# A change to a kernel

A Trainium2 kernel in raw Bass. Each change is traced through the code before it is run; then its result is given, and at the end why.

## The inputs

From the reference program:

~~~python
kernel_name = 'mk_prb_d1_jaxref_r8_17d34e'
~~~

The reference program's inputs, by name, type and shape:

~~~text
L0_attn_hidden_states: float32 [1, 1024, 256]
L0_attn_Wq: float32 [256, 256]
L0_attn_Wk: float32 [256, 256]
L0_attn_Wv: float32 [256, 256]
L0_attn_Wo: float32 [256, 256]
L0_attn_splat_positions: float32 [16, 8, 16]
L0_attn_splat_directions: float32 [16, 8, 16]
L0_attn_splat_log_scales: float32 [16, 8]
L0_attn_splat_log_amplitudes: float32 [16, 8]
L0_attn_directional_strength: float32 []
L0_attn_position_sensitivity: float32 []
L0_attn_gsa_strength: float32 []
L0_ffn_input_ids: int32 [4, 128]
L0_ffn_gate_w: float32 [16, 256]
L0_ffn_gate_b: float32 [16]
L0_ffn_W1: float32 [16, 176, 256]
L0_ffn_W3: float32 [16, 176, 256]
L0_ffn_W2: float32 [16, 256, 176]
L0_ffn_Ws1: float32 [176, 256]
L0_ffn_Ws3: float32 [176, 256]
L0_ffn_Ws2: float32 [256, 176]
~~~

## The kernel

This version passes the check below. Parts that the changes do not touch are left out, as marked.

~~~python
from contextlib import ExitStack
import concourse.bass as bass
from concourse import mybir
def bass_splat_attention_moe_layer(nc, x, wqkvo, params, w13, w2, ws13, ws2, out):
    f32, bf16, u32 = mybir.dt.float32, mybir.dt.bfloat16, mybir.dt.uint32
    ALU, ACT, AX = mybir.AluOpType, mybir.ActivationFunctionType, mybir.AxisListType
    T, D = x.shape
    P = 128
    NT = T // P
    KD = D // P
    H, NS, HD = 16, 8, 16
    E, I, CAP = 16, 176, 128
    I2 = I // 2
    CH = 512
    NC = T // CH
    TC = CH // P
    GH = 2
    NG = H // GH
    GW = GH * HD
    SPL = 3
    WB, XB, YB = 3, 2, 2
    QB = 3
    RUNS = [(0, 0, 3), (48, 1, 2), (80, 2, 1)]
    KR = HD * 6
    KS = KR + 2
    NEG = -1.0e30
    DUMP = E * CAP
    EPS = 1e-5
    SAFE = 40.0
    SCALE = HD ** -0.5
    xn_d = nc.dram_tensor("xn_scratch", (T, D), f32).ap()
    ids_d = nc.dram_tensor("ids_scratch", (DUMP + 2 * T, 1), u32).ap()
    ye_d = nc.dram_tensor("ye_scratch", (E * CAP, D), f32).ap()
    gap_d = nc.dram_tensor("gap_scratch", (NG, 2, GH, T), bf16).ap()
    ctx = ExitStack()
    with ctx:
        def sb(name, shape, dt):
            return ctx.enter_context(nc.sbuf_tensor(name, shape, dt))
        def sem(name):
            return ctx.enter_context(nc.semaphore(name))
# ... lines 41 to 53 left out
        rest_ = sb("rest", [P, 2, T], f32)
# ... lines 55 to 67 left out
        w2_sb = late[0:I2, 0:WB * 2 * D].rearrange("p (b c d) -> p b c d", b=WB, c=2)
        oT = rest_
        w13_sb = sb("w13_sb", [P, WB, KD, 2 * I], f32)
        small = sb("small", [P, 800], f32)
# ... lines 72 to 94 left out
        NPRM = 2 * (2 * HD + 2)
# ... lines 96 to 98 left out
        PS, DS, GG = (prm[:, NPRM + n:NPRM + n + 1] for n in range(3))
        gw_sb = prm[:, NPRM + 3:NPRM + 3 + KD * E].rearrange("p (k e) -> p k e", k=KD)
        gb_sb = prm[:, NPRM + 3 + KD * E:].rearrange("p (o e) -> p o e", o=1)
        par = sb("par", [P, 15, 2], f32)
        (IS2, AMP, NSQ, NRM, RN, PD, PP, HI2, BG, BD, C1, C2, AC, BND, TMP) = [par[:, n, :] for n in range(15)]
# ... lines 104 to 114 left out
        vstd = sb("vstd", [P, 2, NT], f32)
        g_last = sb("g_last", [P, NT, E], f32)
        g_flat = w13_sb[:, 0:2, :, :].rearrange("p b k i -> p (b k i)")
        g_ = [g_flat[:, n * P:(n + 1) * P].rearrange("p (n e) -> p n e", e=E) for n in range(11)] + [g_last[:, :, :]]
        ohs = sb("ohs", [P, NT, E], bf16)
        r_ = sb("r_", [P, 16, NT], f32)
        sidx = sb("sidx", [P, 2, NT], u32)
        gidx = sb("gidx", [P, 2, NT], u32)
        pairw = sb("pairw", [P, 2, NT], f32)
        ids_sb = sb("ids_sb", [P, E], u32)
        ps = ctx.enter_context(nc.psum_tensor("ps", [P, 8, CH], f32))
        psb = ps[:, :, :].rearrange("p b n -> p (b n)").bitcast(bf16).rearrange("p (b n) -> p b n", b=8)
        par_in, wqk_in, wvo_in = (sem(n) for n in ("par_in", "wqk_in", "wvo_in"))
        consts, ones_set, ones_in = sem("consts"), sem("ones_set"), sem("ones_in")
        dve_step, pool_step = sem("dve_step"), sem("pool_step")
        x_in = [sem(f"x_in{n}") for n in range(NC)]
        norm_ready, norm_root, var_ready, var_root = sem("norm_ready"), sem("norm_root"), sem("var_ready"), sem("var_root")
        xn_ready, par_exp, gw_ready, gate_dve, gate_act = (sem(n) for n in ("xn_ready", "par_exp", "gw_ready", "gate_dve", "gate_act"))
        ohs_ready, slots_ready, v_done = sem("ohs_ready"), sem("slots_ready"), sem("v_done")
        first_part, squares, features = sem("first_part"), sem("squares"), sem("features")
        part_done = [sem(f"part_done{n}") for n in range(8)]
        pro_full = sem("pro_full")
        xn_out, ids0_out, ids_out, ids_in = sem("xn_out"), sem("ids0_out"), sem("ids_out"), sem("ids_in")
        qk_in = [sem(f"qk_in{n}") for n in range(QB)]
        f_in = [sem(f"f_in{n}") for n in range(2)]
        aux_full, aux_free, half_free = sem("aux_full"), sem("aux_free"), sem("half_free")
        std_ready, std_exp, gsa_ready, gsa_exp = sem("std_ready"), sem("std_exp"), sem("gsa_ready"), sem("gsa_exp")
        acc_full, acc_free = sem("acc_full"), sem("acc_free")
# ... lines 143 to 145 left out
        xe_in = [sem(f"xe_in{n}") for n in range(XB)]
        w_in = [sem(f"w_in{n}") for n in range(WB)]
        th_ready = sem("th_ready")
        ye_out = [sem(f"ye_out{n}") for n in range(YB)]
# ... lines 150 to 159 left out
        PRO = [("xnT", (k, tq)) for tq in range(NC) for k in range(KD)]
# ... lines 161 to 163 left out
        EMPTIES = {"xnT": "act", "par": "dve", "gate": "dve", "proj": "act", "feat": "act", "v": "v", "proj1": "act"}
        PB = 5
        pro_act, pro_dve = sem("pro_act"), sem("pro_dve")
        emptied = []
        for n, (kind, _) in enumerate(PRO):
            who = EMPTIES[kind]
            emptied.append(({"act": pro_act, "dve": pro_dve, "v": v_done}[who], 1 + sum(EMPTIES[k] == who for k, _ in PRO[:n])))
        N_ACT = sum(EMPTIES[k] == "act" for k, _ in PRO)
        N_DVE = sum(EMPTIES[k] == "dve" for k, _ in PRO)
        def emptied_at(task):
            return emptied[PRO.index(task)][1]
        def x_of(at):
            m, n = divmod(at, 4)
            return qk_half[m][:, n, :] if n < 2 else feat[m][:, n - 2, :]
        def part_of(at, part):
            m, n = divmod(at, 4)
            return split[:, n, part, m, :] if n < 2 else split[:, 2 + m, part, n - 2, :]
        def factor(at):
            return C1[:, at // 4:at // 4 + 1] if at % 4 == 2 else 1.0
        def rest_of_x(at):
            return rest_[:, at, :] if at < 2 else x_of(at)
        PAIRS = [(ic, 2 * p) for ic in range(NC) for p in range((ic + 1) * TC // 2)]
        NP = len(PAIRS)
        NU = 2 * NP
        NSLOT = 4 * NP
        max0 = [("max2", (h,)) for h in range(GH)] + [("max", (h, it, 0)) for h in range(GH) for it in range(2, TC)]
        max1 = [("max", (h, it, pc)) for h in range(GH) for it in range(TC, NT) for pc in range(2)]
        def slotted(*lists):
            slots = [[] for _ in range(NSLOT)]
            for entries in lists:
                for at, t in entries:
                    slots[at].append(t)
            return slots
        ROUTE = 8
        def spread_late(tasks, first, last):
            late_slots = [n for n in range(first, last + 1) if n % 4]
            return [(late_slots[len(late_slots) * n // len(tasks)], t) for n, t in enumerate(tasks)]
        def spread(tasks, first, last):
            return [(first + (last + 1 - first) * n // len(tasks), t) for n, t in enumerate(tasks)]
        def chain(steps, count, at):
            return [(at + NSLOT * (n // 4) + 12 * (n // 2 % 2) + slot, (kind, n))
                    for n in range(count) for kind, slot in steps[n % 2]]
        SHARED = ((("sgu", 2), ("shT", 5), ("sy", 6)), (("sgu", 7), ("shT", 9), ("sy", 10)))
        EXPERT = ((("xT", 0), ("gu", 2), ("hT", 5), ("y", 6)), (("xT", 5), ("gu", 7), ("hT", 9), ("y", 10)))
        maxima = spread_late(max0, 0, 6) + [(9, ("shift", 0))] + spread_late(max1, 7, 20) + [(22, ("shift", 1))]
        LATER = 8
        first_rest = [(n // 2, ("pre", t)) for n, t in enumerate(max1[LATER:])] + [(4, ("pre", ("shift", 1)))]
        first_maxima = spread_late(max0, 5, 9) + [(12, ("shift", 0))] + spread_late(max1, 10, 20) + [(22, ("shift", 1))]
        HALF = [(26, ("square", 0)), (28, ("square", 1)), (31, ("p0", 4)), (34, ("p0", 5)),
                (34, ("feat1", (0, 0))), (35, ("feat1", (0, 1))), (38, ("feat1", (1, 0))), (39, ("feat1", (1, 1))),
                (41, ("product", 1)), (42, ("p0", 6)), (43, ("p0", 7)),
                (42, ("rest", 4)), (43, ("rest", 5)), (44, ("p1", 4)), (45, ("p1", 5)), (46, ("third", 4)), (47, ("third", 5)),
                (48, ("rest", 6)), (49, ("rest", 7)), (50, ("p1", 6)), (51, ("p1", 7)), (52, ("third", 6)), (53, ("third", 7))]
        S_ROUTE, S_EXPERT, S_SHARED, S_ADD = (10, 36), 2 * NSLOT, 6 * NSLOT, 6 * NSLOT + 12
        OWN_AT = (0, 3)
        long = HALF + spread([("route", k) for k in range(ROUTE)], *S_ROUTE)
        long += chain(EXPERT, E, S_EXPERT)
        long += chain(SHARED, NT, S_SHARED)
        long += spread([("add", (k, n)) for n in range(NT) for k in range(2)], S_ADD, 7 * NSLOT + 12)
        AT = {t: at for at, t in long}
        PLAN = []
        for g in range(NG):
            lists = [[(11, ("oT", 0))], [(at - g * NSLOT, t) for at, t in long if at // NSLOT == g]]
            if g:
                lists.append([(3, ("oT", 1))])
            else:
                lists.append(first_rest)
            if g < NG - 1:
                lists.append(maxima if g else first_maxima)
            if g == NG // 2:
                lists.append([(14, ("rows", (0, 0))), (18, ("rows", (0, 1)))])
            if g == NG - 1:
                lists.append([(6, ("out", (TC, 0))), (10, ("out", (TC + 2, 0))), (13, ("rows", (1, 0))),
                              (16, ("out", (0, 2))), (19, ("out", (2, 2)))])
            PLAN.append(slotted(*lists))
        END = [("oT", 1), ("rows", (1, 1)), ("out", (TC, 1)), ("out", (TC + 2, 1))]
        PRE0 = max0 + [("shift", 0)]
        PRE1 = max1[0:LATER]
        AB = 3
        FIRST_WEIGHTS = ("product", 1)
        OWN_E = next(e for e in range(E) if AT["xT", e] >= OWN_AT[1] * NSLOT)
        UNBANKED = ("add", "route", "square", "p0", "p1", "rest", "third", "product")
        CUM = 4
        sequence = [(-1, t) for t in PRE0 + PRE1]
        for g in range(NG):
            for slot_tasks in PLAN[g]:
                sequence += [(-1, t[1]) if t[0] == "pre" else (g, t) for t in slot_tasks
                             if t[0] not in UNBANKED or t == ("route", CUM)]
        sequence += [(NG, t) for t in END]
        order_of = {key: n for n, key in enumerate(sequence)}
        assert len(order_of) == len(sequence)
        DONE_BY = [sum(gg <= g for gg, _ in sequence) for g in range(NG)]
        freed = []
        for n, (_, t) in enumerate(sequence):
            by_act = t[0] == "feat1"
            freed.append((half_free if by_act else aux_free, 1 + sum((u[0] == "feat1") == by_act for _, u in sequence[:n])))
        TANH = [t for _, t in sequence if t[0] in ("gu", "sgu")]
        def place(g, task):
            n = order_of[g, task]
            return 5 + n % AB, n + 1, freed[n][1]
        def full_of(task):
            return place(AT[task] // NSLOT, task)[1]
        def free_of(task):
            return place(AT[task] // NSLOT, task)[2]
        def shape_of(ic, jb):
            off = max(0, jb * P - ic * CH)
            return off, jb // TC == ic
        ROWS_QK = [(n, 2 * n + (1 - 2 * n) * step, h) for step in range(3) for n in range(2) for h in range(GH)]
        ROWS_F = [(n, 2 * n + (1 - 2 * n) * step, h, w) for step in range(3) for n in range(2) for h in range(GH)
                  for w in ((0, 1) if n == 0 and step < 2 else (None,))]
        N_QK, N_F = len(ROWS_QK), len(ROWS_F) + 1
        def load_qk_row(eng, g, b, j, done):
            n, run, h = ROWS_QK[j]
            row, part, num = RUNS[run]
            head = g * GH + h
            m, p0 = head * HD // P, head * HD % P
            src = split[p0:p0 + HD, 0, part:part + 1, m, :].to_broadcast((HD, num, T)) if n == 0 else split[p0:p0 + HD, 1, 0:num, m, :]
            eng.dma_start(stage[n][row:row + num * HD, b, h, :], src).then_inc(done, 16)
        def load_feature_row(eng, g, b, j, done):
            if j == N_F - 1:
                eng.dma_start(fq[KR:KS, b, :, :], gap_d[g:g + 1, :, :, :].rearrange("o s h t -> (o s) h t")).then_inc(done, 16)
                return
            side, run, h, w = ROWS_F[j]
            row, part, num = RUNS[run]
            head = g * GH + h
            m, p0 = head * NS // 64, 64 * side + head * NS % 64
            if w is None:
                parts = slice(part, part + 1) if side == 0 else slice(0, num)
                eng.dma_start((fq, fk)[side][row:row + num * HD, b, h, :],
                              split[p0:p0 + NS, 2 + m, parts, :, :].rearrange("p c w t -> p (c w t)")).then_inc(done, 16)
            else:
                eng.dma_start(fq[row + w:row + num * HD:2, b, h, :],
                              split[p0:p0 + NS, 2 + m, part:part + 1, w, :].to_broadcast((NS, num, T))).then_inc(done, 16)
        def shift_rows(eng, g, ic, to):
            eng.wait_ge(aux_free, place(g, ("shift", ic))[2])
            for h in range(GH):
                eng.dma_start(qs[KR:KS, to % QB, h, ic * CH:(ic + 1) * CH],
                              mT[h * 2 * TC:(h + 1) * 2 * TC, ic, :]).then_inc(shift_in[ic], 16)
        def wait_parts(eng, at, step):
            if step == 2:
                eng.wait_ge(part_done[at], 1)
            else:
                eng.wait_ge((first_part, second_part)[step], at + 1)
        @block.gpsimd
        def _(pool):
            steps = [0]
            def link(ins):
                steps[0] += 1
                ins.then_inc(pool_step, 1)
                pool.wait_ge(pool_step, steps[0])
            def select(t, op, fill, base, pattern, mult):
                return nc.gpsimd.affine_select(out=t, in_=t, compare_op=op, fill=fill, base=base,
                                               pattern=pattern, channel_multiplier=mult)
# ... lines 317 to 365 left out
                    pool.dma_start(gap_d[g:g + 1, :, :, :].rearrange("o s h (i t) -> (o s h i) t", t=P),
                                   own_T[:, :]).then_inc(own_out, 16)
                    pool.wait_ge(own_out, (g + 1) * 16)
                    pool.nop(nofuse=True)
            with pool.If(needed > 0):
                own_rows_of(0, QB - 1, 1)
            pool.nop(nofuse=True).then_inc(gaps_ready, 1)
            def gather(e):
                nc.gpsimd.indirect_dma_start(
                    out=xe[:, e % XB, :], out_offset=None, in_=xn_d[:, :],
                    in_offset=bass.IndirectOffsetOnAxis(ap=ids_sb[:, e:e + 1], axis=0)).then_inc(xe_in[e % XB], 16)
            pool.wait_ge(ids0_out, 16)
            pool.wait_ge(slots_ready, 2)
            for k in range(2):
                for n in range(NT):
                    nc.gpsimd.indirect_dma_start(
                        out=ids_d[:, :], out_offset=bass.IndirectOffsetOnAxis(ap=sidx[:, k, n:n + 1], axis=0),
                        in_=tok[:, n:n + 1], in_offset=None).then_inc(ids_out, 16)
            pool.wait_ge(ids_out, 16 * 2 * NT)
            with nc.allow_non_contiguous_dma(reason="2,048 ids"):
                pool.dma_start(ids_sb[:, :], ids_d[0:DUMP, :].rearrange("(e c) o -> c (e o)", c=CAP)).then_inc(ids_in, 16)
            pool.wait_ge(ids_in, 16)
            pool.wait_ge(xn_out, 16)
            pool.wait_ge(pro_full, len(PRO))
            for e in range(E):
                if e == OWN_E:
                    with pool.If(needed > 0):
# ... lines 393 to 395 left out
                if e >= XB:
                    pool.wait_ge(aux_full, full_of(("xT", e - XB)))
                gather(e)
            for b in range(YB):
# ... lines 400 to 407 left out
        def _(sp):
# ... lines 409 to 412 left out
            for w in range(2):
                sp.dma_start(wt[:, w, :, :], w_v[:, w, :, :]).then_inc(wqk_in, 16)
            for w in range(2, 4):
                sp.dma_start(wt[:, w, :, :], w_v[:, w, :, :]).then_inc(wvo_in, 16)
            sp.wait_ge(ones_set, 2)
            for t in (ks, fk):
# ... lines 419 to 425 left out
                    wait_parts(sp, j // 2 % 2, j // 4)
                load_qk_row(sp, 0, 0, j, qk_in[0])
            for j in range(N_F - 1):
                if ROWS_F[j][0:3] in ((0, 0, 0), (0, 1, 0), (0, 2, 0)):
                    for at in (2, 3):
                        wait_parts(sp, at, ROWS_F[j][1])
                load_feature_row(sp, 0, 0, j, f_in[0])
            sp.wait_ge(zeros_out, 16)
            sp.wait_ge(gaps_ready, 1)
            load_feature_row(sp, 0, 0, N_F - 1, f_in[0])
            for j in range(N_QK):
                load_qk_row(sp, 1, 1, j, qk_in[1])
            def expert_in(e):
                up, down = (w13[e, :, :], w2[e, :, :]) if e < E else (ws13, ws2)
                sp.dma_start(w13_sb[:, e % WB, :, :], up.rearrange("(k p) i -> p k i", p=P)).then_inc(w_in[e % WB], 16)
                sp.dma_start(w2_sb[:, e % WB, :, :], down.rearrange("(k p) d -> p k d", p=I2)).then_inc(w_in[e % WB], 16)
            for g in range(NG):
                for at, tasks in enumerate(PLAN[g]):
                    for kind, a in tasks:
                        if kind == "shift":
                            shift_rows(sp, g, a, g + 1)
                        elif kind == "pre" and a[0] == "shift":
                            shift_rows(sp, -1, a[1], 0)
                        elif kind == "y":
                            sp.wait_ge(aux_free, free_of((kind, a)))
                            sp.dma_start(ye_d[a * CAP:(a + 1) * CAP, :], ye[:, a % YB, :]).then_inc(ye_out[a % YB], 16)
                            if a + WB <= E:
                                expert_in(a + WB)
                        elif (kind, a) == FIRST_WEIGHTS:
                            sp.wait_ge(slots_ready, 2)
                            sp.wait_ge(aux_full, full_of(("feat1", (1, 1))))
                            for e in range(WB):
                                expert_in(e)
                    if g and at == 0:
                        sp.wait_ge(gsa_ready, g * NU)
                        if g == OWN_AT[1]:
                            sp.wait_ge(gaps_ready, 2)
                    if g + 1 < NG:
                        if at == 0 and g + 1 == NG // 2:
                            for n in (6, 7):
                                sp.wait_ge(part_done[n], 1)
                        for j in range(2 * at, min(2 * at + 2, N_F)):
                            load_feature_row(sp, g + 1, (g + 1) % 2, j, f_in[(g + 1) % 2])
                    if g + 2 < NG and 0 <= at - 10 < N_QK:
                        if at == 10 and g + 2 == NG // 2:
                            for n in (4, 5):
                                sp.wait_ge(part_done[n], 1)
                        load_qk_row(sp, g + 2, (g + 2) % QB, at - 10, qk_in[(g + 2) % QB])
            for g, n in ((NG - 1, 0), (NG - 1, 2), (NG, TC), (NG, TC + 2)):
                sp.wait_ge(aux_free, place(g, ("out", (n, 2 if n < TC else 1)))[2])
                sp.dma_start(out[n * P:(n + 2) * P, :].rearrange("(n p) d -> p n d", p=P), acc[:, n:n + 2, :]).then_inc(y_out, 16)
            sp.wait_ge(y_out, 16 * 4)
        @block.scalar
        def _(act):
            A = nc.scalar.activation
            act.dma_start(prm[:, :], params).then_inc(par_in, 16)
            act.wait_ge(var_ready, 1)
            A(vstd[:, 1, :], vstd[:, 0, :], ACT.Sqrt).then_inc(var_root, 1)
            act.wait_ge(norm_ready, 1)
            A(NRM, NSQ, ACT.Sqrt).then_inc(norm_root, 1)
            act.wait_ge(par_in, 16)
            A(IS2, LS, ACT.Exp, scale=-2.0)
            A(AMP, LA, ACT.Exp)
            A(EG_, GG, ACT.Exp, scale=-1.0).then_inc(par_exp, 1)
            def from_proj(m, s, tc, b):
                cols = slice(tc * CH, (tc + 1) * CH)
                if m == 0:
                    A(sq[m][:, s, cols], b, ACT.Square).then_inc(squares, 1)
                elif (s, tc) == (0, 0):
                    act.wait_ge(xn_out, 16)
                A(qk_half[m][:, s, cols], b, ACT.Copy).then_inc(pro_act, 1)
            def from_feat(m, tc, w, b, done):
                A(feat[m][:, w, tc * CH:(tc + 1) * CH], b, ACT.Exp if w == 0 else ACT.Tanh,
                  bias=(BG if w == 0 else BD)[:, m:m + 1]).then_inc(done, 1)
            def evacuate(task):
# ... lines 501 to 504 left out
                if kind == "xnT":
                    k, tq = a
                    A(xnT[:, k, tq * CH:(tq + 1) * CH], b, ACT.Copy).then_inc(pro_act, 1)
                elif kind == "proj":
                    from_proj(0, *a, b)
# ... lines 510 to 516 left out
            def part0(at):
                m, n = divmod(at, 4)
                if n == 3:
                    act.wait_ge(features, m + 1)
                elif n < 2:
                    act.wait_ge(pro_act, emptied_at((("proj", "proj1")[m], (n, 1))))
                elif m == 0:
                    act.wait_ge(pro_act, emptied_at(("feat", (1, 0))))
                else:
                    act.wait_ge(half_free, free_of(("feat1", (1, 0))))
                A(part_of(at, 0), x_of(at), ACT.Copy, scale=factor(at)).then_inc(first_part, 1)
            def part1(at):
                act.wait_ge(second_rest, at + 1)
                A(part_of(at, 1), rest_of_x(at), ACT.Copy).then_inc(second_part, 1)
# ... lines 531 to 565 left out
            for g in range(NG):
                for p, (ic, jb) in enumerate(PAIRS):
                    for turn in range(4):
# ... lines 569 to 574 left out
                        for kind, a in PLAN[g][4 * p + turn]:
                            if kind in ("gu", "sgu"):
                                bank, count, _ = place(g, (kind, a))
                                act.wait_ge(aux_full, count)
                                A(th, ps[:, bank, 0:I], ACT.Tanh, scale=0.5).then_inc(th_ready, 1)
                            elif kind == "square":
                                act.wait_ge(pro_act, emptied_at(("proj1", (a, 1))))
                                A(sq[1][:, a, :], qk_half[1][:, a, :], ACT.Square).then_inc(squares, 1)
                            elif kind == "feat1":
                                bank, count, _ = place(g, (kind, a))
                                act.wait_ge(aux_full, count)
                                from_feat(1, *a, ps[:, bank, :], half_free)
                            elif kind == "p0":
# ... lines 588 to 591 left out
        def _(pe):
            M = nc.tensor.matmul
            pe.wait_ge(ident_ready, 1)
            def proj(m, s, tc, b):
                for k in range(KD):
                    last = M(b, wt[:, s, k, m * P:(m + 1) * P], xnT[:, k, tc * CH:(tc + 1) * CH],
                             start=k == 0, stop=k == KD - 1)
                return last
            def features_of(m, tc, w, b):
                cols = slice(tc * CH, (tc + 1) * CH)
                steps = ((1, qk_half[m]), (0, sq[m])) if w == 0 else ((2, qk_half[m]),)
                for n, (row, src) in enumerate(steps):
                    for s in range(2):
                        side = slice(64 * s, 64 * s + 64)
                        last = M(b[side, :], gT[:, m, row, side], src[:, s, cols], start=n == 0, stop=n == len(steps) - 1)
                return last
            def prologue(n):
# ... lines 609 to 623 left out
                elif kind == "gate":
                    pe.wait_ge(par_in, 16)
                    pe.wait_ge(pro_act, KD * NC)
                    for t in range(NT):
                        for k in range(KD):
                            last = M(b[:, t * E:(t + 1) * E], xnT[:, k, t * P:(t + 1) * P], gw_sb[:, k, :],
                                     start=k == 0, stop=k == KD - 1)
                elif kind in ("proj", "proj1"):
                    pe.wait_ge(wqk_in, 32)
                    pe.wait_ge(pro_act, KD * (a[1] + 1))
                    last = proj(0 if kind == "proj" else 1, *a, b)
                elif kind == "feat":
                    pe.wait_ge(pro_dve, 1)
                    pe.wait_ge(squares, 4)
                    pe.wait_ge(pro_act, emptied_at(("proj", (1, 1))))
                    last = features_of(0, *a, b)
                else:
                    pe.wait_ge(wvo_in, 32)
                    for i in range(2):
                        for k in range(KD):
# ... lines 644 to 646 left out
            def aux(g, t, pr):
# ... lines 648 to 652 left out
                if count > AB:
                    pe.wait_ge(*freed[count - 1 - AB])
                if kind == "max2":
                    for it in range(2):
# ... lines 657 to 660 left out
                elif kind == "max":
                    h, it, pc = a
                    n0, n1 = pc * CH, min((it + 1) * P, (pc + 1) * CH)
                    diag = n1 == (it + 1) * P
                    lhs = qs[0:KR, pr, h, it * P:(it + 1) * P]
                    ins = M(b[:, 0:n1 - n0], lhs, ks[0:KR, pr, h, n0:n1], start=True, stop=not diag)
                    if diag:
                        ins = M(b[:, n1 - n0 - P:n1 - n0], ident_b[:, :], mask_n[:, :], start=False, stop=True)
                elif kind == "shift":
                    pe.wait_ge(mhl_ready, (g + 1) * NC + (a + 1))
                    ins = nc.tensor.transpose(psb[0:2 * GH * TC, bank, 0:P],
                                              mhl[:, a, :, :, :].rearrange("p h s c -> p (h s c)"), ident_b[:, :])
                elif kind == "route":
                    pe.wait_ge(ohs_ready, 1)
                    M(b[:, 0:NT * E], upper[:, :], ohs[:, :, :].rearrange("p n e -> p (n e)"), start=True, stop=False)
                    for tl in range(NT - 1):
                        left = NT - 1 - tl
                        ins = M(b[:, (tl + 1) * E:NT * E].rearrange("p (n e) -> p n e", e=E), ones_b[:, :],
                                ohs[:, tl:tl + 1, :].to_broadcast((P, left, E)), start=False, stop=tl == NT - 2)
                elif kind == "feat1":
                    pe.wait_ge(squares, 6)
                    ins = features_of(1, *a, b)
                elif kind == "xT":
                    pe.wait_ge(xe_in[a % XB], (a // XB + 1) * 16)
                    for k in range(KD):
                        ins = nc.tensor.transpose(b[:, k * P:(k + 1) * P], xe[:, a % XB, k * P:(k + 1) * P], ident[:, :])
                elif kind in ("gu", "sgu"):
                    e = a if kind == "gu" else E
                    if kind == "gu":
                        pe.wait_ge(aux_free, free_of(("xT", a)))
                    pe.wait_ge(w_in[e % WB], (e // WB + 1) * 32)
                    for k in range(KD):
                        lhs = xeT[:, k, :] if kind == "gu" else xnT[:, k, a * P:(a + 1) * P]
                        ins = M(b[:, 0:2 * I], lhs, w13_sb[:, e % WB, k, :], start=k == 0, stop=k == KD - 1)
                elif kind in ("hT", "shT"):
                    pe.wait_ge(aux_free, free_of((kind.replace("hT", "gu"), a)))
                    for c in range(2):
                        ins = nc.tensor.transpose(b[0:I2, c * P:(c + 1) * P], hh[:, c * I2:(c + 1) * I2], ident[:, :])
                elif kind in ("y", "sy"):
                    pe.wait_ge(aux_free, free_of((kind.replace("y", "hT"), a)))
                    wb = (a if kind == "y" else E) % WB
                    for c in range(2):
                        ins = M(b[:, 0:D], hT[:, c, :], w2_sb[:, wb, c, :], start=c == 0, stop=c == 1)
                elif kind == "oT":
                    pe.wait_ge(acc_free, g * NC if a == 1 else g * NC + 1)
                    for i in range(TC):
                        ins = nc.tensor.transpose(b[:, i * P:(i + 1) * P], pv_sb[:, i * P:(i + 1) * P], ident[:, :])
                elif kind == "rows":
                    k, tq = a
                    pe.wait_ge(o_ready, NG // 2 * NC if k == 0 else (NG - 1) * NC + tq + 1)
                    for i in range(TC):
                        ins = nc.tensor.transpose(b[:, i * P:(i + 1) * P], o_nat[:, tq * TC + i, k * P:(k + 1) * P], ident[:, :])
                else:
# ... lines 714 to 716 left out
                    for kk in halves:
                        at = NG // 2 if kk == 0 else NG - 1 if tq == 0 else NG
                        pe.wait_ge(aux_free, place(at, ("rows", (kk, tq)))[2])
                    for i in range(2):
                        for kk in halves:
                            ins = M(b[:, i * D:(i + 1) * D], oT[:, kk, (n + i) * P:(n + i + 1) * P], wt[:, 3, kk, :],
                                    start=kk == halves[0], stop=kk == halves[-1])
                ins.then_inc(aux_full, 1)
            def std(g, p, s):
                ic, jb = PAIRS[p]
# ... lines 727 to 740 left out
            def splat(g, p, s):
                ic, jb = PAIRS[p]
                pr = g % 2
                off, _ = shape_of(ic, jb + s)
                pe.wait_ge(std_exp, g * NU + (2 * p + s + 1))
                for h in range(GH):
                    ins = M(ps[:, 1 + 2 * s + h, off:CH], fk[:, pr, h, (jb + s) * P:(jb + s + 1) * P],
                            fq[:, pr, h, ic * CH + off:(ic + 1) * CH], start=False, stop=True,
                            skip_group_check=True)
                ins.then_inc(gsa_ready, 1)
# ... lines 751 to 806 left out
            pe.wait_ge(pro_dve, N_DVE)
            pe.wait_ge(pro_act, N_ACT)
            pe.wait_ge(v_done, NT // 2)
            pe.wait_ge(ones_in, 32)
            std(0, 0, 0)
            std(0, 0, 1)
            for g in range(NG):
                pr = g % 2
                for p in range(NP):
                    def slot(n):
                        for t in PLAN[g][4 * p + n]:
                            if t[0] == "pre":
                                aux(-1, t[1], 0)
                                continue
                            if t[0] in ("max", "max2"):
                                pe.wait_ge(qk_in[(g + 1) % QB], ((g + 1) // QB + 1) * (16 * N_QK))
                            aux(g, t, (g + 1) % QB)
# ... lines 824 to 834 left out
                    for s in range(2):
# ... lines 836 to 841 left out
                        if s == 0:
                            slot(3)
                if g + 1 == OWN_AT[1]:
                    with pe.If(needed > 0):
# ... lines 846 to 852 left out
        def _(dve):
            V = nc.vector
            steps = [0]
            def link(ins):
                steps[0] += 1
                ins.then_inc(dve_step, 1)
                dve.wait_ge(dve_step, steps[0])
            def tt(out, a, b, op):
                return V.tensor_tensor(out, a, b, op)
            def rest_of(at):
                dve.wait_ge(first_part, at + 1)
                if at in (4, 5):
                    dve.wait_ge(half_free, free_of(("feat1", (1, 1))))
                V.scalar_tensor_tensor(out=rest_of_x(at), in0=x_of(at), scalar=factor(at),
                                       in1=part_of(at, 0), op0=ALU.mult, op1=ALU.subtract).then_inc(second_rest, 1)
            def third_of(at):
                dve.wait_ge(second_rest, at + 1)
                dve.wait_ge(second_part, at + 1)
                tt(part_of(at, 2), rest_of_x(at), part_of(at, 1), ALU.subtract).then_inc(part_done[at], 1)
            for t in range(NT):
                dve.wait_ge(x_in[t // TC], 16)
                ins = V.bn_stats(stats[:, t, :], acc[:, t, :])
            link(ins)
            for t in range(NT):
                ins = V.bn_aggr(mv[:, t, :], stats[:, t, :])
            link(ins)
            V.tensor_scalar(vstd[:, 0, :], mv[:, :, 1], EPS, None, ALU.add).then_inc(var_ready, 1)
            dve.wait_ge(par_in, 16)
            tt(tmp16[:, 0, :, :], dire, dire, ALU.mult)
            link(tt(tmp16[:, 1, :, :], pos, pos, ALU.mult))
# ... lines 883 to 889 left out
            def over_dims(col):
                return col.unsqueeze(2).to_broadcast((P, 2, HD))
# ... lines 892 to 921 left out
            G = [g[:, :, :] for g in g_]
            R = [r_[:, n, :] for n in range(16)]
            def row(r):
                return r.unsqueeze(2).to_broadcast((P, NT, E))
# ... lines 926 to 934 left out
            def gate():
                n = PRO.index(("gate", 0))
                dve.wait_ge(pro_full, n + 1)
                V.tensor_copy(G[0], ps[:, n % PB, 0:NT * E].rearrange("p (n e) -> p n e", e=E)).then_inc(pro_dve, 1)
                dve.wait_ge(pro_dve, 3)
                V.scalar_tensor_tensor(out=G[1], in0=G[0], scalar=-1.0, in1=G[0], op0=ALU.mult, op1=ALU.max).then_inc(gate_dve, 1)
                V.tensor_scalar(G[5], G[0], 0.0, None, ALU.max)
            def plus_one():
                dve.wait_ge(gate_act, 1)
                V.tensor_scalar(G[3], G[2], 1.0, None, ALU.add).then_inc(gate_dve, 1)
                dve.wait_ge(gate_dve, 2)
                link(V.tensor_scalar(G[6], G[3], -1.0, None, ALU.add))
                link(V.tensor_scalar(G[7], G[6], 0.0, None, ALU.is_equal))
                link(tt(G[6], G[6], G[7], ALU.add))
                V.reciprocal(G[8], G[6])
                link(tt(G[9], G[7], G[2], ALU.mult))
                link(tt(G[8], G[8], G[2], ALU.mult))
            def softplus():
                dve.wait_ge(gate_act, 2)
                link(tt(G[8], G[8], G[4], ALU.mult))
                link(tt(G[8], G[8], G[9], ALU.add))
                tt(G[11], G[8], G[5], ALU.add).then_inc(gate_dve, 1)
            choose, score, oh = G[11], G[10], [G[2], G[5]]
            def top(k):
                link(V.reduce_max(R[0], choose, AX.X))
                link(tt(G[1], choose, row(R[0]), ALU.is_ge))
                link(tt(G[1], G[1], iota_r[:, :, :], ALU.mult))
                link(V.reduce_max(R[1], G[1], AX.X))
                link(tt(oh[k], G[1], row(R[1]), ALU.is_equal))
            def taken(k):
                link(tt(G[1], oh[k], score, ALU.mult))
                link(V.reduce_sum(R[2 + k], G[1], AX.X))
            def slot_of(k):
# ... lines 968 to 978 left out
                link(tt(R[13], R[12], dump[:, k, :], ALU.add))
                V.tensor_copy(sidx[:, k, :], R[13]).then_inc(slots_ready, 1)
            def route(g, k):
                if k == 0:
                    dve.wait_ge(gate_act, 3)
# ... lines 984 to 995 left out
                elif k == CUM:
                    bank, full, count = place(g, ("route", CUM))
                    dve.wait_ge(aux_full, full)
                    V.tensor_copy(G[7], ps[:, bank, 0:NT * E].rearrange("p (n e) -> p n e", e=E)).then_inc(aux_free, 1)
                    dve.wait_ge(aux_free, count)
                    link(tt(G[8], G[7], iota_s[:, :, :], ALU.add))
                elif k < ROUTE - 1:
                    slot_of(k - CUM - 1)
            def aux(g, t):
# ... lines 1005 to 1020 left out
                b = ps[:, bank, :]
                dve.wait_ge(aux_full, full)
                if kind == "max2":
                    V.reduce_max(mx[:, 0, a[0], 0, 0:1], b[:, 0:P], AX.X)
                    V.reduce_max(mx[:, 0, a[0], 1, 0:1], b[:, P:3 * P], AX.X).then_inc(aux_free, 1)
                elif kind == "max":
                    h, it, pc = a
                    n0, n1 = pc * CH, min((it + 1) * P, (pc + 1) * CH)
                    V.reduce_max(mx[:, it // TC, h, it % TC, pc:pc + 1], b[:, 0:n1 - n0], AX.X).then_inc(aux_free, 1)
                    if t == max0[-1] or t == max1[-1]:
                        ic = it // TC
                        dve.wait_ge(aux_free, count)
                        if ic == 0:
                            link(V.tensor_scalar(mneg[:, 0, :, :], mx[:, 0, :, :, 0], -1.0, None, ALU.mult))
# ... lines 1035 to 1039 left out
                elif kind == "shift":
                    if g >= 0:
                        dve.wait_ge(shift_in[a], (g + 1) * 32)
                    V.tensor_copy(mT[:, a, :], psb[0:2 * GH * TC, bank, 0:P]).then_inc(aux_free, 1)
                elif kind == "xT":
                    V.tensor_copy(xeT, b[:, 0:D].rearrange("p (k c) -> p k c", k=KD)).then_inc(aux_free, 1)
                elif kind in ("gu", "sgu"):
                    dve.wait_ge(th_ready, TANH.index(t) + 1)
                    link(V.scalar_tensor_tensor(out=h1, in0=th, scalar=1.0, in1=b[:, 0:I], op0=ALU.add, op1=ALU.mult))
                    V.scalar_tensor_tensor(out=hh, in0=h1, scalar=0.5, in1=b[:, I:2 * I],
                                           op0=ALU.mult, op1=ALU.mult).then_inc(aux_free, 1)
                elif kind in ("hT", "shT"):
                    V.tensor_copy(hT, b[0:I2, 0:2 * P].rearrange("p (k c) -> p k c", k=2)).then_inc(aux_free, 1)
                elif kind == "y":
                    if a >= YB:
                        dve.wait_ge(ye_out[a % YB], a // YB * 16)
                    V.tensor_copy(ye[:, a % YB, :], b[:, 0:D]).then_inc(aux_free, 1)
                elif kind == "sy":
                    tt(acc[:, a, :], b[:, 0:D], acc[:, a, :], ALU.add).then_inc(aux_free, 1)
                    dve.wait_ge(aux_free, count)
                elif kind == "oT":
                    of = g - 1 if a == 1 else g
                    o4 = b.rearrange("p (n v c) -> p n v c", n=TC, v=4)
                    link(V.reciprocal(rec[:, :, :], o4[:, :, :, HD]))
                    link(tt(recw[:, :, :], rec[:, :, :], blendw[:, :].unsqueeze(1).to_broadcast((P, TC, 4)), ALU.mult))
                    tt(onv[:, :, :, :], o4[:, :, :, 0:HD], recw[:, :, :].unsqueeze(3).to_broadcast((P, TC, 4, HD)), ALU.mult).then_inc(aux_free, 1)
                    dve.wait_ge(aux_free, count)
                    dst = o_nat[:, a * TC:(a + 1) * TC, of * GW:(of + 1) * GW].rearrange("p n (h d) -> p n h d", h=GH)
                    tt(dst, onv[:, :, 0:2, :], onv[:, :, 2:4, :], ALU.add).then_inc(o_ready, 1)
                elif kind == "rows":
                    k, tq = a
                    V.tensor_copy(oT[:, k, tq * CH:(tq + 1) * CH], b).then_inc(aux_free, 1)
                else:
                    n, k = a
                    dst = acc[:, n:n + 2, :].rearrange("p n d -> p (n d)")
                    tt(dst, b, dst, ALU.add).then_inc(aux_free, 1)
                    dve.wait_ge(aux_free, count)
            def evac(of, ic):
                dve.wait_ge(acc_full, of * NC + ic + 1)
                V.tensor_copy(pv_sb[:, :], ps[:, 0, :]).then_inc(acc_free, 1)
            def product(m):
                if m == 0:
                    dve.wait_ge(pro_act, emptied_at(("feat", (1, 1))))
                else:
                    dve.wait_ge(half_free, free_of(("feat1", (1, 1))))
                V.scalar_tensor_tensor(out=feat[m][:, 1, :], in0=feat[m][:, 0, :], scalar=C2[:, m:m + 1], in1=feat[m][:, 1, :],
                                       op0=ALU.mult, op1=ALU.mult).then_inc(features, 1)
            rest_of(1)
            third_of(0)
            third_of(1)
            product(0)
            rest_of(2)
            rest_of(3)
            third_of(2)
            third_of(3)
            dve.wait_ge(wide_ready, 1)
            needed = dve.value_load(wide[0:1, 0:1], min_val=0, max_val=1)
# ... lines 1097 to 1150 left out
_INS = ["x", "wqkvo", "params", "w13", "w2", "ws13", "ws2"]
def kernel(**inputs):
# ... lines 1153 to 1156 left out
    def a(name):
        return np.asarray(inputs[name])
    def c(v):
        return np.ascontiguousarray(v)
# ... lines 1161 to 1182 left out
    for name in _INS:
        v = c(laid[name])
        arrays[f"in_{name}_dram"] = v
        args.append(nc.dram_tensor(f"in_{name}_dram", v.shape, mb.dt.from_np(v.dtype), kind="ExternalInput").ap())
    out = nc.dram_tensor("out_dram", (x.shape[1], x.shape[2]), mb.dt.from_np(x.dtype), kind="ExternalOutput").ap()
# ... lines 1188 to 1191 left out
~~~

## The check

Each version is built for the chip and then run in the instruction-level simulator with its race detector on. The run must end, and the outputs must be finite and agree with the reference within bounds. A version can fail by a data race, a semaphore race, a deadlock, NaN or inf, wrong values, a read of memory that it has not written, or a refusal by the build. The simulator fills memory that was never written with NaN and refuses most reads of bytes that still belong to an earlier tile.

## Change 1, to the kernel above

~~~diff
--- before.py
+++ after.py
@@ -124,7 +124,7 @@
         ids_sb = sb("ids_sb", [P, E], u32)
         ps = ctx.enter_context(nc.psum_tensor("ps", [P, 8, CH], f32))
         psb = ps[:, :, :].rearrange("p b n -> p (b n)").bitcast(bf16).rearrange("p (b n) -> p b n", b=8)
-        par_in, wqk_in, wvo_in = (sem(n) for n in ("par_in", "wqk_in", "wvo_in"))
+        par_in, wqk_in, wvo_in, ws_in = (sem(n) for n in ("par_in", "wqk_in", "wvo_in", "ws_in"))
         consts, ones_set, ones_in = sem("consts"), sem("ones_set"), sem("ones_in")
         dve_step, pool_step = sem("dve_step"), sem("pool_step")
         x_in = [sem(f"x_in{n}") for n in range(NC)]
@@ -200,25 +200,25 @@
             return [(late_slots[len(late_slots) * n // len(tasks)], t) for n, t in enumerate(tasks)]
         def spread(tasks, first, last):
             return [(first + (last + 1 - first) * n // len(tasks), t) for n, t in enumerate(tasks)]
-        def chain(steps, count, at):
-            return [(at + NSLOT * (n // 4) + 12 * (n // 2 % 2) + slot, (kind, n))
-                    for n in range(count) for kind, slot in steps[n % 2]]
+        def chain(steps, count, at, period):
+            return [(at + period * (n // 2) + slot, (kind, n)) for n in range(count) for kind, slot in steps[n % 2]]
         SHARED = ((("sgu", 2), ("shT", 5), ("sy", 6)), (("sgu", 7), ("shT", 9), ("sy", 10)))
         EXPERT = ((("xT", 0), ("gu", 2), ("hT", 5), ("y", 6)), (("xT", 5), ("gu", 7), ("hT", 9), ("y", 10)))
         maxima = spread_late(max0, 0, 6) + [(9, ("shift", 0))] + spread_late(max1, 7, 20) + [(22, ("shift", 1))]
         LATER = 8
         first_rest = [(n // 2, ("pre", t)) for n, t in enumerate(max1[LATER:])] + [(4, ("pre", ("shift", 1)))]
         first_maxima = spread_late(max0, 5, 9) + [(12, ("shift", 0))] + spread_late(max1, 10, 20) + [(22, ("shift", 1))]
-        HALF = [(26, ("square", 0)), (28, ("square", 1)), (31, ("p0", 4)), (34, ("p0", 5)),
-                (34, ("feat1", (0, 0))), (35, ("feat1", (0, 1))), (38, ("feat1", (1, 0))), (39, ("feat1", (1, 1))),
-                (41, ("product", 1)), (42, ("p0", 6)), (43, ("p0", 7)),
-                (42, ("rest", 4)), (43, ("rest", 5)), (44, ("p1", 4)), (45, ("p1", 5)), (46, ("third", 4)), (47, ("third", 5)),
-                (48, ("rest", 6)), (49, ("rest", 7)), (50, ("p1", 6)), (51, ("p1", 7)), (52, ("third", 6)), (53, ("third", 7))]
-        S_ROUTE, S_EXPERT, S_SHARED, S_ADD = (10, 36), 2 * NSLOT, 6 * NSLOT, 6 * NSLOT + 12
+        HALF = [(2, ("square", 0)), (3, ("square", 1)),
+                (4, ("feat1", (0, 1))), (5, ("feat1", (1, 1))), (6, ("feat1", (0, 0))), (7, ("feat1", (1, 0))),
+                (8, ("p0", 4)), (9, ("p0", 5)), (26, ("rest", 4)), (28, ("rest", 5)), (30, ("p1", 4)), (32, ("p1", 5)),
+                (34, ("third", 4)), (36, ("third", 5)), (40, ("product", 1)), (41, ("p0", 6)), (44, ("p0", 7)),
+                (44, ("rest", 6)), (46, ("rest", 7)), (48, ("p1", 6)), (52, ("p1", 7)), (52, ("third", 6)), (56, ("third", 7))]
+        LAST_FEAT = ("feat1", (1, 0))
+        S_ROUTE, S_SHARED, S_EXPERT, S_ADD = (7, 27), 18, 2 * NSLOT, 6 * NSLOT + 12
         OWN_AT = (0, 3)
         long = HALF + spread([("route", k) for k in range(ROUTE)], *S_ROUTE)
-        long += chain(EXPERT, E, S_EXPERT)
-        long += chain(SHARED, NT, S_SHARED)
+        long += chain(EXPERT, E, S_EXPERT, 12)
+        long += chain(SHARED, NT, S_SHARED, 8)
         long += spread([("add", (k, n)) for n in range(NT) for k in range(2)], S_ADD, 7 * NSLOT + 12)
         AT = {t: at for at, t in long}
         PLAN = []
@@ -240,7 +240,6 @@
         PRE0 = max0 + [("shift", 0)]
         PRE1 = max1[0:LATER]
         AB = 3
-        FIRST_WEIGHTS = ("product", 1)
         OWN_E = next(e for e in range(E) if AT["xT", e] >= OWN_AT[1] * NSLOT)
         UNBANKED = ("add", "route", "square", "p0", "p1", "rest", "third", "product")
         CUM = 4
@@ -375,8 +374,8 @@
                     out=xe[:, e % XB, :], out_offset=None, in_=xn_d[:, :],
                     in_offset=bass.IndirectOffsetOnAxis(ap=ids_sb[:, e:e + 1], axis=0)).then_inc(xe_in[e % XB], 16)
             pool.wait_ge(ids0_out, 16)
-            pool.wait_ge(slots_ready, 2)
             for k in range(2):
+                pool.wait_ge(slots_ready, k + 1)
                 for n in range(NT):
                     nc.gpsimd.indirect_dma_start(
                         out=ids_d[:, :], out_offset=bass.IndirectOffsetOnAxis(ap=sidx[:, k, n:n + 1], axis=0),
@@ -435,10 +434,10 @@
             load_feature_row(sp, 0, 0, N_F - 1, f_in[0])
             for j in range(N_QK):
                 load_qk_row(sp, 1, 1, j, qk_in[1])
+            sp.dma_start(w13_sb[:, WB - 1, :, :], ws13.rearrange("(k p) i -> p k i", p=P)).then_inc(ws_in, 16)
             def expert_in(e):
-                up, down = (w13[e, :, :], w2[e, :, :]) if e < E else (ws13, ws2)
-                sp.dma_start(w13_sb[:, e % WB, :, :], up.rearrange("(k p) i -> p k i", p=P)).then_inc(w_in[e % WB], 16)
-                sp.dma_start(w2_sb[:, e % WB, :, :], down.rearrange("(k p) d -> p k d", p=I2)).then_inc(w_in[e % WB], 16)
+                sp.dma_start(w13_sb[:, e % WB, :, :], w13[e, :, :].rearrange("(k p) i -> p k i", p=P)).then_inc(w_in[e % WB], 16)
+                sp.dma_start(w2_sb[:, e % WB, :, :], w2[e, :, :].rearrange("(k p) d -> p k d", p=I2)).then_inc(w_in[e % WB], 16)
             for g in range(NG):
                 for at, tasks in enumerate(PLAN[g]):
                     for kind, a in tasks:
@@ -449,13 +448,18 @@
                         elif kind == "y":
                             sp.wait_ge(aux_free, free_of((kind, a)))
                             sp.dma_start(ye_d[a * CAP:(a + 1) * CAP, :], ye[:, a % YB, :]).then_inc(ye_out[a % YB], 16)
-                            if a + WB <= E:
+                            if a + WB < E:
                                 expert_in(a + WB)
-                        elif (kind, a) == FIRST_WEIGHTS:
+                        elif (kind, a) == LAST_FEAT:
+                            sp.wait_ge(aux_full, full_of(LAST_FEAT))
+                            sp.dma_start(w2_sb[:, WB - 1, :, :], ws2.rearrange("(k p) d -> p k d", p=I2)).then_inc(ws_in, 16)
+                        elif (kind, a) == ("route", ROUTE - 1):
                             sp.wait_ge(slots_ready, 2)
-                            sp.wait_ge(aux_full, full_of(("feat1", (1, 1))))
-                            for e in range(WB):
+                            for e in range(WB - 1):
                                 expert_in(e)
+                        elif (kind, a) == ("sy", NT - 1):
+                            sp.wait_ge(aux_free, free_of(("sy", NT - 1)))
+                            expert_in(WB - 1)
                     if g and at == 0:
                         sp.wait_ge(gsa_ready, g * NU)
                         if g == OWN_AT[1]:
@@ -678,27 +682,31 @@
                         ins = M(b[:, (tl + 1) * E:NT * E].rearrange("p (n e) -> p n e", e=E), ones_b[:, :],
                                 ohs[:, tl:tl + 1, :].to_broadcast((P, left, E)), start=False, stop=tl == NT - 2)
                 elif kind == "feat1":
-                    pe.wait_ge(squares, 6)
+                    if a[1] == 0:
+                        pe.wait_ge(squares, 6)
+                    pe.wait_ge(pro_act, emptied_at(("proj1", (1, 1))))
                     ins = features_of(1, *a, b)
                 elif kind == "xT":
                     pe.wait_ge(xe_in[a % XB], (a // XB + 1) * 16)
                     for k in range(KD):
                         ins = nc.tensor.transpose(b[:, k * P:(k + 1) * P], xe[:, a % XB, k * P:(k + 1) * P], ident[:, :])
                 elif kind in ("gu", "sgu"):
-                    e = a if kind == "gu" else E
+                    wb = a % WB if kind == "gu" else WB - 1
                     if kind == "gu":
                         pe.wait_ge(aux_free, free_of(("xT", a)))
-                    pe.wait_ge(w_in[e % WB], (e // WB + 1) * 32)
+                        pe.wait_ge(w_in[wb], (a // WB + 1) * 32)
+                    else:
+                        pe.wait_ge(ws_in, 32)
                     for k in range(KD):
                         lhs = xeT[:, k, :] if kind == "gu" else xnT[:, k, a * P:(a + 1) * P]
-                        ins = M(b[:, 0:2 * I], lhs, w13_sb[:, e % WB, k, :], start=k == 0, stop=k == KD - 1)
+                        ins = M(b[:, 0:2 * I], lhs, w13_sb[:, wb, k, :], start=k == 0, stop=k == KD - 1)
                 elif kind in ("hT", "shT"):
                     pe.wait_ge(aux_free, free_of((kind.replace("hT", "gu"), a)))
                     for c in range(2):
                         ins = nc.tensor.transpose(b[0:I2, c * P:(c + 1) * P], hh[:, c * I2:(c + 1) * I2], ident[:, :])
                 elif kind in ("y", "sy"):
                     pe.wait_ge(aux_free, free_of((kind.replace("y", "hT"), a)))
-                    wb = (a if kind == "y" else E) % WB
+                    wb = a % WB if kind == "y" else WB - 1
                     for c in range(2):
                         ins = M(b[:, 0:D], hT[:, c, :], w2_sb[:, wb, c, :], start=c == 0, stop=c == 1)
                 elif kind == "oT":
@@ -862,7 +870,7 @@
             def rest_of(at):
                 dve.wait_ge(first_part, at + 1)
                 if at in (4, 5):
-                    dve.wait_ge(half_free, free_of(("feat1", (1, 1))))
+                    dve.wait_ge(half_free, free_of(LAST_FEAT))
                 V.scalar_tensor_tensor(out=rest_of_x(at), in0=x_of(at), scalar=factor(at),
                                        in1=part_of(at, 0), op0=ALU.mult, op1=ALU.subtract).then_inc(second_rest, 1)
             def third_of(at):
@@ -1081,7 +1089,7 @@
                 if m == 0:
                     dve.wait_ge(pro_act, emptied_at(("feat", (1, 1))))
                 else:
-                    dve.wait_ge(half_free, free_of(("feat1", (1, 1))))
+                    dve.wait_ge(half_free, free_of(LAST_FEAT))
                 V.scalar_tensor_tensor(out=feat[m][:, 1, :], in0=feat[m][:, 0, :], scalar=C2[:, m:m + 1], in1=feat[m][:, 1, :],
                                        op0=ALU.mult, op1=ALU.mult).then_inc(features, 1)
             rest_of(1)
~~~

### Trace

1. The hunks, in order.
 - Semaphores: `ws_in` is added.
 - `chain`: takes a period. `HALF` is retimed and `feat1` reordered, `LAST_FEAT` is named, `S_ROUTE` becomes (7, 27), `S_SHARED` 18, with period 8 for shared and 12 for experts.
 - `FIRST_WEIGHTS`: removed.
 - Pool: the `slots_ready` wait moves inside the k loop, over `sidx`.
 - SP: early load of `ws13` into `w13_sb[:, WB - 1]`, and `expert_in` loses its shared arm.
 - SP task loop: `ws2` into `w2_sb[:, 2]` after `LAST_FEAT`, experts 0 and 1 at the last `route`, expert 2 at the last `sy`.
 - PE: `feat1` waits, weight slot and wait of `gu`/`sgu`, weight slot of `y`/`sy`.
 - DVE: `rest_of` and `product` wait for `LAST_FEAT`.

2. Sizes. `out` tasks run over 0, 2, TC, TC+2 and `squares` reaches 4 from two s and NC column chunks, so NC = 2, TC = 4, NT = 8, T = 1024. `PAIRS` has 2 + 4 = 6 entries, so NSLOT = 24. KD = 2, since KD = D // P with D = 256 and P = 128.

3. `feat1` reorder. They now sit at slots 4 (0,1), 5 (1,1), 6 (0,0), 7 (1,0) of g = 0. ACT frees them in that order, so `half_free` is 4 at `LAST_FEAT`. Could `rest_of(4)` overwrite `qk_half[1]` while PE still reads it? It waits for value 4, after all four PE reads. `product(1)` and `p0(6)` need `feat[1]`; the former waits for `LAST_FEAT`, the latter for (1,0), the same task. The squares sit at ACT slots 2 and 3, before ACT's slot 4, and PE's wait for 6 is only on w = 0, the only case that reads `sq`. No cycle appears.

4. Pool. `slot_of(0)` and `slot_of(1)` are routes 5 and 6, at slots 7+21·5//8 = 20 and 22. Each ends in the copy into `sidx[:, k, :]` that increments `slots_ready`. Only DVE increments it, in order, so value k+1 covers row k. This closes.

5. Weights.
 - Does `ws13` in `w13_sb[:, 2]` hit the gate buffers? `g_flat` is `w13_sb[:, 0:2]`, 2·2·352 = 1408 floats, and its 11 pieces of 128 end at 1408. Slot 2 is clear of it.
 - Experts 0 and 1 overwrite those buffers after `slots_ready` 2. Route 7 falls past `elif k < ROUTE - 1`, with no later arm printed, and route 6 is the last printed arm.
 - `ws_in` gets 16 + 16 and PE waits for 32.
 - Expert 2 goes into slot 2 only after `free_of(("sy", 7))`, when all shared matmuls are done. `w_in[2]` then counts 32 for e = 2, which matches `(2 // 3 + 1) * 32`.
 - What else `late` and `small` overlay is in omitted lines.

6. Shared chain by hand, `18 + 8 * (n // 2) + slot`.
 - n = 0: sgu 20, shT 23, sy 24. n = 1: sgu 25, shT 27, sy 28.
 - n = 2: sgu 28, after sy(1) in list order.
 - n = 6 (base 42): sgu 44, shT 47, sy 48. n = 7: sgu 49, shT 51, sy 52.
 Within the chain each block finishes before the next starts. Is `th` safe between blocks? PE's `shT(n)` waits for the `aux_free` of `sgu(n)` before `sgu(n+1)` issues, so ACT's `aux_full` wait covers the DVE read.

7. Expert chain. `48 + 12 * (n // 2) + slot` gives e = 0: xT 48, gu 50, hT 53, y 54. Does it overlap the shared tail? Merged order in g = 2, with `long` holding experts before shared: slot 0 xT(0), sy(6); slot 1 sgu(7); slot 2 gu(0); slot 3 shT(7); slot 4 sy(7); slot 5 hT(0). So `gu(0)` falls between `sgu(7)` and `shT(7)`. In the earlier version the shared chain started at slot 144, after the last expert's y at 48+84+10 = 142.

8. The buffer between them. DVE writes `hh` for both kinds: `V.scalar_tensor_tensor(out=hh, in0=h1, scalar=0.5, ...)`. PE reads it in `shT`: `nc.tensor.transpose(b[0:I2, ...], hh[:, c * I2:(c + 1) * I2], ident[:, :])`. `hh` carries no buffer index, so `gu(0)` rewrites the bytes that `shT(7)` must read.

9. Does any wait order them?
 - PE's `shT(7)` waits `aux_free` for `free_of(("sgu", 7))`, a count below that of `gu(0)`.
 - Its bank wait is `freed[count - 1 - AB]`. The max tasks of `spread_late(max0, 0, 6)` fall at slots 1, 1, 2, 3, 5, 6, and the order is sgu(7), max2, max2, gu(0), max, shT(7). Three back from shT(7) is the second max2, which DVE retires before gu(0).
 - In the other direction, DVE's `gu(0)` waits for `aux_full` of `gu(0)` and for `th_ready`. Both can be met before `shT(7)` has run, since PE issues `shT(7)` after `gu(0)`.
 Neither side waits for the other, so DVE's write of `hh` and PE's read are unordered. The Trainium skill's architecture page says engines run in parallel and synchronise only through semaphores.

10. `th` at the same place: ACT writes it for `gu(0)` after that task's `aux_full`. PE's `gu(0)` bank wait is three back, `sgu(7)` itself, so DVE has finished reading the old `th`. `hT` also holds: `shT(7)` and `sy(7)` both precede `hT(0)` on PE, and DVE writes the second `hT` only after that task's `aux_full`.

11. Forecast. The retimed features, the scatter and the weight slots close in the printed lines. The interleave of shared block 7 with expert 0 on the single `hh` does not. It follows from fixed slot numbers, so it is there on every schedule, with PE's transpose of `hh` unordered against DVE's write for expert 0. If DVE wins, token block 7 gets expert 0's hidden values in its shared output, but the detector should meet the unordered pair first. The expected failure is a data race on `hh` in g = 2.

Verdict before the run: it fails with a data race (chance of passing: 4 in 100).

### Result

The version failed with a data race.

~~~text
RaceCondition: Single-core race (core 0)
WRITE(small) without proper synchronization with prior op READ(small) which is PE instruction #541, but this WRITE is only synchronized with PE instructions through #534.
Prior Instruction I-2585 :  PE Matmult wait:S[aux_free]>=99 out=[dt.float32@ps_set+3584:[[4096, 88], [1, 128]]] in=[dt.float32@ident_set:[[128, 128], [1, 128]], dt.float32@small_set+352:[[800, 128], [1, 88]]] start_tensor_calc=True stop_tensor_calc=True is_transpose=True tile_size=(128, 128) tile_position=(0, 0) 
Current Instruction I-5168 : DVE TensorScalarPtr wait:S[dve_step]>=79 out=[dt.float32@small_set+352:[[800, 128], [1, 176]]] in=[dt.float32@small_set+176:[[800, 128], [1, 176]], 0.5, dt.float32@ps_set+2736:[[4096, 128], [1, 176]]] op0=AluOpType.mult reverse0=False op1=AluOpType.mult reverse1=False apply_transpose=False is_tensor_scalar_addr=False is_scalar_tensor_tensor=True is_tensor_tensor_scan=False negate_second_output=False  update:S[aux_free]++1
~~~

## Trying a fix

Steps 7 to 9 found this fault. I-2585 is the first transpose of `shT(7)`, reading columns 352 to 439 of `small` into bank 7; I-5168 is DVE's `hh` write for `gu(0)`, reading bank 5. PE #541 comes after #534, the last instruction covered. The shared block must end its `hh` read before `gu(0)`.

~~~diff
--- before.py
+++ after.py
@@ -215,5 +215,5 @@
                 (44, ("rest", 6)), (46, ("rest", 7)), (48, ("p1", 6)), (52, ("p1", 7)), (52, ("third", 6)), (56, ("third", 7))]
         LAST_FEAT = ("feat1", (1, 0))
-        S_ROUTE, S_SHARED, S_EXPERT, S_ADD = (7, 27), 18, 2 * NSLOT, 6 * NSLOT + 12
+        S_ROUTE, S_SHARED, S_EXPERT, S_ADD = (7, 27), 16, 2 * NSLOT, 6 * NSLOT + 12
         OWN_AT = (0, 3)
         long = HALF + spread([("route", k) for k in range(ROUTE)], *S_ROUTE)
~~~

With `S_SHARED` 16, `sgu(7)`, `shT(7)` and `sy(7)` sit at 47, 49 and 50; `gu(0)` stays at 50. Its `aux_full` count then covers PE's read of `hh`, and `sy(7)` still precedes `hT(0)`. Period 8 and the expert slots stay. `sgu(0)` moves to 18, after `LAST_FEAT` at 7. Left-out overlays of `small` or `late`, slot 23 for a `sgu`, and a second fault hidden by the first are the risks. Chance of passing: 77 in 100.

The patched version passed the check.

With the shared chain two slots earlier, the check found no race on `hh` and no second fault behind it; the patched version was not run on a chip. The patch cures the fault by order of issue, with no added wait. It gives up no part of the change: the early loads, period 8 and the overlap stay, since `sy(7)` still follows `gu(0)` in slot 50.

## Why change 1 failed

The rule comes from the code: with one `hh`, only one block may stand between DVE's write and PE's transpose. PE issues in program order and DVE waits for `aux_full` of its own `gu` or `sgu`, so that wait covers every earlier transpose of `hh`, but none issued later. The original kept the chains apart, the experts ending at 142 and the first `sgu` coming at 146.

A chip would be exposed too: the Trainium skill's architecture page says engines synchronise only through semaphores, so `shT(7)` could transpose expert 0's values (not run).

The trace in hindsight. Steps 7 to 9 decided it: the merged order of g = 2, the single `hh`, and the waits on both sides.

Step 8 took the single buffer from use, since its definition is left out; small+352 in both instructions confirms it. Step 5 left the overlays of `late` and `small` open and leaned on a partly omitted `route`. The patched version, with the same early weight loads, passed the check, so the checker found nothing there.

To carry over. When two task chains that share single-buffered scratch are rescheduled to meet, merge their last and first slots by hand and check that each scratch write still follows the other chain's last read through a wait.
